# Second-half low parts of the kernel1 exponentials moved from the Vector engine to GpSimd, with one semaphore for all sixteen and a reordered Vector tail

A Trainium2 kernel in raw Bass, reviewed for correctness before it was run.

## The reference

~~~python
import numpy as np
import jax
import jax.numpy as jnp
def _softmax(x, axis=-1):
    return jax.nn.softmax(x, axis=axis)
def _gelu(x):
    return jax.nn.gelu(x, approximate=True)
def _silu(x):
    return jax.nn.silu(x)
def _sigmoid(x):
    return jax.nn.sigmoid(x)
def _layernorm(x, axis=-1, eps=1e-05):
    m = jnp.mean(x, axis=axis, keepdims=True)
    v = jnp.var(x, axis=axis, keepdims=True)
    return (x - m) / jnp.sqrt(v + eps)
def _scatter_add(tgt, idx, src, axis=0):
    return tgt.at[idx].add(src)
def _segment_sum(src, seg, n):
    return jax.ops.segment_sum(src, seg, n)
kernel_name = 'mk_sandwich_d1_jaxref_r4_7f2b18'
def setup_inputs(seed: int=0):
    np.random.seed(seed)
    _w = jnp.asarray
    def _L0_attn_setup():
        import jax, jax.numpy as jnp
        import numpy as np
        B, N, DIM = (4, 1024, 256)
        H, M = (16, 64)
        HD = DIM // H
        def iterative_inv(mat, n_iter=6):
            m = mat.shape[-1]
            I = jnp.eye(m, dtype=mat.dtype)
            K = mat
            denom = jnp.max(jnp.sum(K, axis=-2), axis=-1)[:, :, None, None]
            V = jnp.swapaxes(K, -1, -2) / denom
            for _ in range(n_iter):
                KV = jnp.matmul(K, V)
                V = jnp.matmul(0.25 * V, 13 * I - jnp.matmul(KV, 15 * I - jnp.matmul(KV, 7 * I - KV)))
            return V
        def _reference_tuple_inner(x, w_qkv, w_proj):
            b, n, c = x.shape
            qkv = (x @ w_qkv).reshape(b, n, 3, H, HD)
            qkv = jnp.transpose(qkv, (2, 0, 3, 1, 4))
            Q, K, V = (qkv[0], qkv[1], qkv[2])
            Q = Q / jnp.asarray(HD ** 0.5, dtype=Q.dtype)
            Q_l = Q.reshape(b, H, M, n // M, HD).mean(axis=-2)
            K_l = K.reshape(b, H, M, n // M, HD).mean(axis=-2)
            kernel1 = jax.nn.softmax(jnp.einsum('bhnd,bhmd->bhnm', Q, K_l), axis=-1)
            kernel2 = jax.nn.softmax(jnp.einsum('bhmd,bhkd->bhmk', Q_l, K_l), axis=-1)
            kernel3 = jax.nn.softmax(jnp.einsum('bhmd,bhnd->bhmn', Q_l, K), axis=-1)
            SV = jnp.matmul(jnp.matmul(kernel1, iterative_inv(kernel2)), jnp.matmul(kernel3, V))
            SV = jnp.transpose(SV, (0, 2, 1, 3)).reshape(b, n, c)
            out = SV @ w_proj
            return (out, SV)
        key = jax.random.key(seed)
        k1, k2, k3 = jax.random.split(key, 3)
        x = jax.random.normal(k1, (B, N, DIM), dtype=jnp.float32)
        w_qkv = jax.random.normal(k2, (DIM, 3 * DIM), dtype=jnp.float32) * 0.02
        w_proj = jax.random.normal(k3, (DIM, DIM), dtype=jnp.float32) * 0.02
        return {'x': x, 'w_qkv': w_qkv, 'w_proj': w_proj}
    _L0_attn_in = _L0_attn_setup()
    def _L0_ffn_setup():
        import jax, jax.numpy as jnp
        import numpy as np
        E = 8
        D = 256
        DO = 256
        R = 64
        H = 64
        B, T = (8, 512)
        key = jax.random.key(seed)
        ks = jax.random.split(key, 12)
        s = lambda k, shape, fan: jax.random.normal(k, shape, jnp.float32) / np.sqrt(fan)
        return {'x': jax.random.normal(ks[0], (B, T, D), jnp.float32), 'W_base': s(ks[1], (D, DO), D), 'b_base': jnp.zeros((DO,), jnp.float32), 'Wd1': s(ks[2], (E, D, H), D), 'bd1': jnp.zeros((E, H), jnp.float32), 'Wd2': s(ks[3], (E, H, D), H), 'bd2': jnp.zeros((E, D), jnp.float32), 'Wa_down': s(ks[4], (E, D, R), D), 'ba_down': jnp.zeros((E, R), jnp.float32), 'Wa_up': s(ks[5], (E, R, DO), R), 'ba_up': jnp.zeros((E, DO), jnp.float32)}
    _L0_ffn_in = _L0_ffn_setup()
    _d = {'L0_attn_x': _L0_attn_in['x'], 'L0_attn_w_qkv': _L0_attn_in['w_qkv'], 'L0_attn_w_proj': _L0_attn_in['w_proj'], 'L0_ffn_W_base': _L0_ffn_in['W_base'], 'L0_ffn_b_base': _L0_ffn_in['b_base'], 'L0_ffn_Wd1': _L0_ffn_in['Wd1'], 'L0_ffn_bd1': _L0_ffn_in['bd1'], 'L0_ffn_Wd2': _L0_ffn_in['Wd2'], 'L0_ffn_bd2': _L0_ffn_in['bd2'], 'L0_ffn_Wa_down': _L0_ffn_in['Wa_down'], 'L0_ffn_ba_down': _L0_ffn_in['ba_down'], 'L0_ffn_Wa_up': _L0_ffn_in['Wa_up'], 'L0_ffn_ba_up': _L0_ffn_in['ba_up']}
    _x0 = _d['L0_attn_x']
    _d['L0_attn_x'] = jax.random.normal(jax.random.fold_in(jax.random.key(seed), 1), (16, 1024, 256), dtype=_x0.dtype)
    del _x0
    return _d
def reference(L0_attn_x, L0_attn_w_qkv, L0_attn_w_proj, L0_ffn_W_base, L0_ffn_b_base, L0_ffn_Wd1, L0_ffn_bd1, L0_ffn_Wd2, L0_ffn_bd2, L0_ffn_Wa_down, L0_ffn_ba_down, L0_ffn_Wa_up, L0_ffn_ba_up):
    def _L0_attn_ref(x, w_qkv, w_proj):
        import jax, jax.numpy as jnp
        import numpy as np
        B, N, DIM = (4, 1024, 256)
        H, M = (16, 64)
        HD = DIM // H
        def iterative_inv(mat, n_iter=6):
            m = mat.shape[-1]
            I = jnp.eye(m, dtype=mat.dtype)
            K = mat
            denom = jnp.max(jnp.sum(K, axis=-2), axis=-1)[:, :, None, None]
            V = jnp.swapaxes(K, -1, -2) / denom
            for _ in range(n_iter):
                KV = jnp.matmul(K, V)
                V = jnp.matmul(0.25 * V, 13 * I - jnp.matmul(KV, 15 * I - jnp.matmul(KV, 7 * I - KV)))
            return V
        def _reference_tuple_inner(x, w_qkv, w_proj):
            b, n, c = x.shape
            qkv = (x @ w_qkv).reshape(b, n, 3, H, HD)
            qkv = jnp.transpose(qkv, (2, 0, 3, 1, 4))
            Q, K, V = (qkv[0], qkv[1], qkv[2])
            Q = Q / jnp.asarray(HD ** 0.5, dtype=Q.dtype)
            Q_l = Q.reshape(b, H, M, n // M, HD).mean(axis=-2)
            K_l = K.reshape(b, H, M, n // M, HD).mean(axis=-2)
            kernel1 = jax.nn.softmax(jnp.einsum('bhnd,bhmd->bhnm', Q, K_l), axis=-1)
            kernel2 = jax.nn.softmax(jnp.einsum('bhmd,bhkd->bhmk', Q_l, K_l), axis=-1)
            kernel3 = jax.nn.softmax(jnp.einsum('bhmd,bhnd->bhmn', Q_l, K), axis=-1)
            SV = jnp.matmul(jnp.matmul(kernel1, iterative_inv(kernel2)), jnp.matmul(kernel3, V))
            SV = jnp.transpose(SV, (0, 2, 1, 3)).reshape(b, n, c)
            out = SV @ w_proj
            return (out, SV)
        return _reference_tuple_inner(x, w_qkv, w_proj)[0]
    def _L0_ffn_ref(x, W_base, b_base, Wd1, bd1, Wd2, bd2, Wa_down, ba_down, Wa_up, ba_up):
        import jax, jax.numpy as jnp
        import numpy as np
        E = 8
        D = 256
        DO = 256
        R = 64
        H = 64
        B, T = (8, 512)
        base = jnp.einsum('btd,do->bto', x, W_base) + b_base
        h = jax.nn.relu(jnp.einsum('btd,edh->ebth', x, Wd1) + bd1[:, None, None, :])
        recon = jnp.einsum('ebth,ehd->ebtd', h, Wd2) + bd2[:, None, None, :]
        losses = jnp.mean((recon - x[None]) ** 2, axis=(2, 3))
        idx = jnp.argmin(losses, axis=0)
        a = jax.nn.relu(jnp.einsum('btd,bdr->btr', x, Wa_down[idx]) + ba_down[idx][:, None, :])
        adapter_out = jnp.einsum('btr,bro->bto', a, Wa_up[idx]) + ba_up[idx][:, None, :]
        return base + adapter_out
    x = L0_attn_x
    x = x + _layernorm(_L0_attn_ref(_layernorm(x, axis=-1), L0_attn_w_qkv, L0_attn_w_proj), axis=-1)
    x = x + _layernorm(_L0_ffn_ref(_layernorm(x, axis=-1), L0_ffn_W_base, L0_ffn_b_base, L0_ffn_Wd1, L0_ffn_bd1, L0_ffn_Wd2, L0_ffn_bd2, L0_ffn_Wa_down, L0_ffn_ba_down, L0_ffn_Wa_up, L0_ffn_ba_up), axis=-1)
    return x
_drawn_inputs = setup_inputs
def setup_inputs(seed=0):
    import zlib
    import numpy as np
    out = dict(_drawn_inputs(seed))
    spreads = {'L0_ffn_b_base': (0.0, 0.1),
     'L0_ffn_bd1': (0.0, 0.1),
     'L0_ffn_bd2': (0.0, 0.1),
     'L0_ffn_ba_down': (0.0, 0.1),
     'L0_ffn_ba_up': (0.0, 0.1)}
    factors = {}
    for name, (base, spread) in spreads.items():
        noise = np.random.default_rng([zlib.crc32(name.encode()), seed]).standard_normal(out[name].shape)
        drawn = base * np.exp(spread * noise) if base else spread * noise
        out[name] = jnp.asarray(drawn.astype(out[name].dtype))
    for name, factor in factors.items():
        out[name] = (out[name] * factor).astype(out[name].dtype)
    return out
~~~

## The kernel before

This version passed the check below.

Parts that the change does not touch are left out, as marked.

~~~python
from contextlib import ExitStack
import concourse.bass as bass
from concourse import mybir
F32 = mybir.dt.float32
F16 = mybir.dt.float16
U32 = mybir.dt.uint32
ALU = mybir.AluOpType
ACT = mybir.ActivationFunctionType
AX = mybir.AxisListType
class Signal:
    def __init__(self, sem, per_batch, unit=1):
        self.sem, self.per_batch, self.unit = sem, per_batch, unit
    def at(self, batch, events):
        return (batch * self.per_batch + events) * self.unit
def first(batch):
    return isinstance(batch, int) and batch == 0
def sandwich_kernel(nc, x, w_qkv, w_proj, W_base, b_base, Wd1, bd1, Wd2, bd2, Wa_down, ba_down, Wa_up, ba_up, out):
    B, N, C = x.shape
    P = 128
    T = N // P
    KC = C // P
    HEADS, M = 16, 64
    D = C // HEADS
    PAIRS = HEADS // 2
    GROUP = N // M
    NE, _, HID = Wd1.shape
    EP = NE // 2
    EH = NE * HID
    HALF = N // 2
    EPS = 1e-5
    TINY = 1e-15
    FOLD = 128.0
    XA = M + D
    HD2 = 2 * D
    GP = P // HD2
    GR = P + C + P
    ESLOTS = 8
    SHIFT = 1.0
    SVS = 0.25
    ctx = ExitStack()
    with ctx:
        def sb(name, shape, dt=F32):
            return ctx.enter_context(nc.sbuf_tensor(name, shape, dt))
        def sig(name, per_batch, unit=1):
            return Signal(ctx.enter_context(nc.semaphore(name)), per_batch, unit)
# ... lines 46 to 88 left out
        QS = sb("QS", [P, PAIRS, N], F16)
        KS = sb("KS", [P, PAIRS, N], F16)
# ... lines 91 to 94 left out
        LB = sb("LB", [P, 2, 2, 2, P], F16)
        LC = sb("LC", [P, 2, 2, M], F16)
        V = sb("V", [P, T, PAIRS, HD2])
        E = sb("E", [P, ESLOTS, HALF])
# ... lines 99 to 112 left out
        X = sb("X", [P, PAIRS, XA])
# ... lines 114 to 119 left out
        Z = sb("Z", [P, 3, PAIRS, D])
# ... lines 121 to 124 left out
        H = sb("H", [P, 2, T, EH], F16)
# ... lines 126 to 137 left out
        ringA = [ctx.enter_context(nc.psum_tensor(f"ringA{i}", [P, 512], F32)) for i in range(3)]
        ringF = [ctx.enter_context(nc.psum_tensor(f"ringF{i}", [P, 512], F32)) for i in range(2)]
        NS = [ctx.enter_context(nc.psum_tensor(f"NS{i}", [P, 512], F32)) for i in range(2)]
        KV = ctx.enter_context(nc.psum_tensor("KV", [P, 512], F32))
        USES_A = ([("pk", k) for k in range(4)] + [("kl", 0), ("ql", 0)] + [("pv", k) for k in range(2)]
# ... lines 143 to 148 left out
        USES_A += [("f1", 0)]
        USES_A += [("s1", k) for k in range(8)] + [("ss", 1)] + [("s1", k) for k in range(8, 16)]
        USES_A += [("pr", 0), ("pr", 1), ("pl", 0), ("pr", 2), ("pr", 3)]
        AHEAD = ("pl",)
        USES_F = ([("xs", 0)] + [("h", k) for k in range(T)] + [("gr", k) for k in range(EP)] + [("ls", 0)]
# ... lines 154 to 169 left out
        def last_reader(b, kind, k):
            uses, n = (USES_A, 3) if (kind, k) in USES_A else (USES_F, 2)
            at = uses.index((kind, k))
            if kind in AHEAD:
# ... lines 174 to 179 left out
            kind, k = uses[at - n]
            return freed[kind], b + 1 if kind in AHEAD else b, k + 1
        s_load = sig("weights_loaded", 1, 16)
        s_qkv = sig("qkv_weights_loaded", 1, 16)
# ... lines 184 to 191 left out
        s_apart = ctx.enter_context(nc.semaphore("apart"))
# ... lines 193 to 215 left out
        m3_step = sig("m3_step", 4)
        f3T = sig("f3T", 1)
        fold3 = sig("fold3", 1, 16)
        m1_step = sig("m1_step", 3)
        f1T = sig("f1T", 1)
        fold1 = sig("fold1", 1, 16)
        kv_full = sig("kv_full", 2 * T)
        w_done = sig("w_done", 3)
        wt_full = sig("wt_full", 1)
        ns_full = sig("ns_full", 4 * 5)
        ns_b = sig("ns_b", 2 * 5)
        ns_t = sig("ns_t", 2 * 5)
        ns_x = sig("ns_x", 2 * 5)
        ns_g = sig("ns_g", 5)
        u_done = sig("u_done", 1)
        th_full = sig("th_full", 4)
        th_done = sig("th_done", 4)
        y_step = sig("y_step", 2)
        e1_lo = sig("e1_low_first", 8)
        e1_lo2 = sig("e1_low_second", 8)
        sv_hi = sig("sv_hi", 4)
        sv_lo = sig("sv_lo", 4)
        ao_done = sig("ao_done", T)
        x1_done = sig("x1_done", 2)
        xn2 = sig("xn2", T)
        x2hi = sig("x2hi", 2)
        x2lo = sig("x2lo", 2)
        x2t_in = [sig(f"x2_transposed{g}", 1, 16) for g in range(2)]
        h_hi = sig("h_hi", T)
        x2s = sig("x2s", 4)
        ax = sig("ax", 1)
        rt = sig("route", 2)
        sel = sig("selected", 3)
        hid_done = sig("hid_done", 2)
        yn = sig("y_normed", T)
        y_done = sig("y_done", 2)
        chan = lambda w: w.rearrange("(k p) n -> p k n", p=P)
        wtmp = E[:, :, :].rearrange("p a n -> p (a n)")
# ... lines 254 to 281 left out
        N_LOADS = 1 + KC * 2 + 1 + 1 + 6
        block = ctx.enter_context(nc.Block())
        POOL_FOLD = 3
        POOL_EARLY = 16
        POOL_ATTN = 21
        POOL_CONSTS = 34
        POOL_PROJ = POOL_CONSTS + 3
        POOL_DONE = POOL_CONSTS + 17
        DVE_QKV_MAX = 2
        DVE_QKV_ROWS = 4
        DVE_QKV = 12
        DVE_FFN_SUMS = 14
        DVE_FFN_MAX = 15
        DVE_FFN_ROWS = 17
        DVE_FFN_SCALES = 22
# ... lines 297 to 300 left out
        def _(sp):
# ... lines 302 to 327 left out
            def residual(b):
                if not first(b):
                    sp.wait_ge(y_done.sem, y_done.at(b - 1, 2))
                    sp.sem_inc(s_apart, 1)
                else:
                    sp.wait_ge(s_setpe.sem, 4)
                sp.dma_start(xres[:, :, :], tok(x[b, :, :])).then_inc(x_res.sem, 16)
# ... lines 335 to 363 left out
            def body(b, more):
# ... lines 365 to 370 left out
                for j in range(4):
# ... lines 372 to 379 left out
                    S = KS if j < 2 else QS
                    for q in range(4):
                        if j == 2 and q == 2 and not first(b):
                            transposes2(b - 1)
                        for a, part in enumerate((0, 1, 0)):
                            sp.dma_start(S[32 * a:32 * a + 32, 4 * (j % 2) + q, :],
                                         stage[32 * q:32 * q + 32, j % 2, part, :]).then_inc(stk[j].sem, 16)
                sp.wait_ge(freed["f1"].sem, freed["f1"].at(b, 1))
                sp.sem_inc(s_apart, 1)
# ... lines 389 to 403 left out
        def _(pool):
# ... lines 405 to 446 left out
            def ffn_weights():
                pool.wait_ge(s_set.sem, DVE_FFN_SCALES)
                dn = lambda k: f_dn[:, k, :].rearrange("p (e h) -> p e h", e=NE)
                for src, col, hi, lo in ((f_proj, 4, wproj[:, 0, :, :], wproj[:, 1, :, :]), (f_d1, 1, wd1[:, 0, :, :], wd1[:, 1, :, :]), (f_base, 2, wbase[:, 0, :, :], wbase[:, 1, :, :]),
# ... lines 451 to 453 left out
                    step(pool.tensor_copy(hi, src))
                    step(pool.tensor_tensor(lo, src, hi, ALU.subtract))
                    if col == 4:
                        assert made[0] == POOL_PROJ
# ... lines 458 to 461 left out
            def inverse_std(b, i, eps):
# ... lines 463 to 473 left out
                if i == 2:
                    ins = pool.tensor_scalar(nmr[:, i, :], vtmp[:, i, :], -1.0, SHIFT, ALU.mult, ALU.add)
                else:
                    ins = pool.tensor_scalar(nmr[:, i, :], vtmp[:, i, :], -1.0, None, ALU.mult)
                ins.then_inc(rs_done[i].sem, 1)
# ... lines 479 to 482 left out
            G = T // 2
            def norm1(b):
                inverse_std(b, 0, eps_ln)
                for g in range(2):
                    if g:
                        pool.wait_ge(xhi.sem, xhi.at(b, 1))
                        pool.sem_inc(s_apart, 1)
                        pool.wait_ge(xlo.sem, xlo.at(b, 1))
                        pool.sem_inc(s_apart, 1)
                    else:
                        if not first(b):
                            pool.wait_ge(xhi.sem, xhi.at(b - 1, 2))
                            pool.sem_inc(s_apart, 1)
                        if b >= 2:
                            pool.wait_ge(sv_lo.sem, sv_lo.at(b - 2, 4))
                            pool.sem_inc(s_apart, 1)
                    for t in range(G):
                        ins = affine_norm(xtmp[:, t, :], xin[:, g * G + t, :], 0, g * G + t)
                    ins.then_inc(xn1.sem, 1)
                    pool.wait_ge(xhi.sem, xhi.at(b, g + 1))
                    pool.sem_inc(s_apart, 1)
                    pool.tensor_tensor(xin16[:, g * G:(g + 1) * G, C:2 * C], xtmp[:, :, :],
                                       xin16[:, g * G:(g + 1) * G, 0:C], ALU.subtract).then_inc(xlo.sem, 1)
            def exponentials1_lo(b):
                for k in range(ESLOTS):
                    pool.wait_ge(freed["s1"].sem, freed["s1"].at(b, k + 1))
                    pool.sem_inc(s_apart, 1)
                    pool.tensor_tensor(E1[:, k, 1, :], E1f[:, k % 2, :], E1[:, k, 0, :], ALU.subtract).then_inc(e1_lo.sem, 1)
            def attn_residual(b):
                inverse_std(b, 1, eps_attn)
                for t in range(T):
                    ins = affine_norm(ao[:, t, :], ao[:, t, :], 1, t)
                    ins.then_inc(ao_done.sem, 1)
            def norm2(b):
                inverse_std(b, 2, eps_ln)
                if not first(b):
                    pool.wait_ge(y_out.sem, y_out.at(b - 1, 1))
                    pool.sem_inc(s_apart, 1)
                for t in range(T):
                    affine_norm(yout[:, t, :], xres[:, t, :], 2, t).then_inc(xn2.sem, 1)
                for g in range(2):
                    pool.wait_ge(x2hi.sem, x2hi.at(b, g + 1))
                    pool.sem_inc(s_apart, 1)
                    pool.tensor_tensor(x16[:, g * G:(g + 1) * G, 1, :], yout[:, g * G:(g + 1) * G, :],
                                       x16[:, g * G:(g + 1) * G, 0, :], ALU.subtract).then_inc(x2lo.sem, 1)
            def ffn_residual(b):
                inverse_std(b, 3, eps_ffn)
                for t in range(T):
                    affine_norm(yout[:, t, :], yout[:, t, :], 3, t).then_inc(yn.sem, 1)
                for g in range(2):
                    pool.wait_ge(yn.sem, yn.at(b, (g + 1) * G))
                    pool.sem_inc(s_apart, 1)
                    pool.tensor_tensor(yout[:, g * G:(g + 1) * G, :], yout[:, g * G:(g + 1) * G, :],
                                       xres[:, g * G:(g + 1) * G, :], ALU.add).then_inc(y_done.sem, 1)
            def body(b, more):
                if not first(b):
                    norm2(b - 1)
                if more:
                    norm1(b + 1)
                exponentials1_lo(b)
                if first(b):
                    ffn_weights()
                else:
                    ffn_residual(b - 1)
                attn_residual(b)
# ... lines 548 to 557 left out
        def _(act):
            A = nc.scalar.activation
            act.wait_ge(s_setp.sem, POOL_FOLD)
            A(KS[0:2 * PAIRS, :, :], fsel.unsqueeze(2).to_broadcast([2 * PAIRS, PAIRS, N]), ACT.Copy).then_inc(s_fold.sem, 1)
            def take(b, kind, k):
                act.wait_ge(full[kind].sem, full[kind].at(b, k + 1))
                return bank(kind, k)
            def halves1(b, groups):
                for g in groups:
                    act.wait_ge(xn1.sem, xn1.at(b, g + 1))
                    A(xin16[:, 4 * g:4 * g + 4, 0:C], xtmp[:, :, :], ACT.Copy).then_inc(xhi.sem, 1)
            def pooled(b):
                A(xlT[:, 0, :, :], take(b, "pl", 0)[:, 0:P].rearrange("p (k m) -> p k m", k=KC), ACT.Copy)\
                    .then_inc(xl_hi.sem, 1)
            def staged(b, js):
                for j in js:
                    if j >= 2:
                        act.wait_ge(stk[j - 2].sem, stk[j - 2].at(b, 12))
                    for h in range(2):
                        k = 2 * j + h
# ... lines 578 to 600 left out
            def kernel2_exp(b):
                act.wait_ge(k2.sem, k2.at(b, 2))
                A(K2c[:, :, :], K2c[:, :, :], ACT.Exp, scale=score_scale[:, 0:1]).then_inc(k2e.sem, 1)
            def kernel2_transposed(b):
                for q in range(2):
                    act.wait_ge(k2t_full.sem, k2t_full.at(b, q + 1))
                    A(K2Tc[:, 4 * q:4 * q + 4, :], NS[1 - q][:, 0:4 * M].rearrange("p (a m) -> p a m", a=4), ACT.Copy)\
                        .then_inc(k2t_blk.sem, 1)
            def fold_rows3(b):
                A(F3T[:, :], take(b, "f3", 0)[0:2 * PAIRS, :].bitcast(F16)[:, 0:P], ACT.Copy).then_inc(freed["f3"].sem, 1)
            def fold_rows1(b):
                A(F1T, take(b, "f1", 0)[0:4 * PAIRS, :].bitcast(F16), ACT.Copy).then_inc(freed["f1"].sem, 1)
            def exp3(b, k):
                ps = take(b, "s3", k)
                if k >= ESLOTS:
                    act.wait_ge(kv_full.sem, kv_full.at(b, k - ESLOTS + 1))
                A(E[:, k % ESLOTS, :], ps[:, :], ACT.Exp, scale=score_scale[:, 0:1]).then_inc(freed["s3"].sem, 1)
            def exp1(b, k):
                ps = take(b, "s1", k)
                if k == 0:
                    act.wait_ge(kv_full.sem, kv_full.at(b, 2 * T))
                if k >= ESLOTS:
                    act.wait_ge(full["sv"].sem, full["sv"].at(b, (k - ESLOTS) // GP + 1))
                if k >= ESLOTS + 2:
                    act.wait_ge(e1_lo2.sem, e1_lo2.at(b, k - ESLOTS - 1))
                elif k >= 2:
                    act.wait_ge(e1_lo.sem, e1_lo.at(b, k - 1))
                elif not first(b):
                    act.wait_ge(e1_lo2.sem, e1_lo2.at(b - 1, ESLOTS))
                A(E1[:, k % ESLOTS, 0, :], ps[:, :], ACT.Exp, scale=score_scale[:, 0:1])
                A(E1f[:, k % 2, :], ps[:, :], ACT.Exp, scale=score_scale[:, 0:1]).then_inc(freed["s1"].sem, 1)
            def attended_hi(b, i):
                act.wait_ge(freed["sv"].sem, freed["sv"].at(b, i + 1))
                A(stage[:, i % 2, 0, (i // 2) * HALF:(i // 2 + 1) * HALF], xsv[:, i % 2, :], ACT.Copy).then_inc(sv_hi.sem, 1)
            def ns_copy(b, k):
                for q in range(2):
                    act.wait_ge(ns_b.sem, ns_b.at(b, 2 * k + q + 1))
                    A(T1[:, 4 * q:4 * q + 4, :], NS[q][:, 0:4 * XA].rearrange("p (a n) -> p a n", a=4), ACT.Copy)\
                        .then_inc(ns_t.sem, 1)
            def attn_out(b, ks):
                for k in ks:
                    A(ao[:, 2 * k:2 * k + 2, :], take(b, "pr", k)[:, :].rearrange("p (t c) -> p t c", t=2), ACT.Copy)\
                        .then_inc(freed["pr"].sem, 1)
            def halves2(b, groups):
                if not first(b):
                    act.wait_ge(full["gr"].sem, full["gr"].at(b - 1, EP))
                for g in groups:
                    act.wait_ge(xn2.sem, xn2.at(b, 4 * g + 4))
                    A(x16[:, 4 * g:4 * g + 4, 0, :], yout[:, 4 * g:4 * g + 4, :], ACT.Copy).then_inc(x2hi.sem, 1)
            def sums2(b):
# ... lines 651 to 653 left out
            def adapter(b):
                for k in range(2):
                    if k == 0:
                        act.wait_ge(sel.sem, sel.at(b, 3))
                    A(hid[0:HID, k * HALF:(k + 1) * HALF], take(b, "dn", k)[0:HID, :], ACT.Relu,
                      scale=scale_w[0:HID, 3:4], bias=bsel[:, 0:1]).then_inc(freed["dn"].sem, 1)
# ... lines 660 to 662 left out
            def ffn_reduction():
                act.wait_ge(s_set.sem, DVE_FFN_SCALES)
                act.wait_ge(s_setp.sem, POOL_CONSTS)
                for e in range(2):
                    rows = slice(e * HID, (e + 1) * HID)
# ... lines 668 to 670 left out
                for e in range(2):
# ... lines 672 to 674 left out
                    A(R2[rows, :, P + C + e * HID:P + C + (e + 1) * HID], blocks, ACT.Identity, scale=hid_sc[rows, 3:4])
                act.wait_ge(s_red.sem, 1)
                A(rcol[:, :], rcol[:, :], ACT.Identity, scale=hid_sc[:, 2:3]).then_inc(s_red.sem, 1)
                act.wait_ge(s_red.sem, 2)
                for q in range(EP):
                    ins = A(R2[:, q, P:P + C], f_w2[:, q, :], ACT.Identity, scale=hid_sc[:, 1:2], bias=rcol[:, q:q + 1])
                ins.then_inc(s_red.sem, 1)
            def body(b, more):
                ffn = not first(b)
                staged(b, (0, 1))
# ... lines 685 to 709 left out
                for k in range(5):
# ... lines 711 to 713 left out
                    if first(b) and k == 0:
                        act.wait_ge(s_setpe.sem, 1)
                        for c in range(KC):
                            A(f_w2T[:, c, :, :], ringF[c][:, :].rearrange("p (q n) -> p q n", q=EP), ACT.Copy).then_inc(s_w2t.sem, 1)
# ... lines 718 to 720 left out
                    if k == 3:
                        exp1(b, 6)
                        exp1(b, 7)
                    if more and k < 2:
                        halves1(b + 1, (k,))
                if ffn:
                    for k in range(4):
                        ffn_out(b - 1, k)
                if first(b):
                    ffn_reduction()
                for k in range(ESLOTS, 2 * ESLOTS):
                    exp1(b, k)
                    if k in (9, 11):
# ... lines 734 to 756 left out
        def _(pe):
            MM = nc.tensor.matmul
            TR = nc.tensor.transpose
            made = [0]
            def ffn_weights(part):
                if part == 0:
                    pe.wait_ge(s_load.sem, 16 * N_LOADS)
# ... lines 764 to 803 left out
            PASSES = ((0, 0), (1, 0), (0, 1))
# ... lines 805 to 943 left out
            def scores3(b, k):
# ... lines 945 to 948 left out
                rows = 96 + 2 * PAIRS
                for j in range(GP):
                    p = g * GP + j
                    ins = MM(ps[:, j * P:(j + 1) * P], KS[0:rows, p, t * P:(t + 1) * P], QlB[0:rows, p, :], start=True, stop=True)
                done(ins, "s3")
            def sum_values(b, k):
# ... lines 955 to 960 left out
                for i in range(2):
                    for j in range(GP):
                        p = g * GP + j
                        ins = MM(KV[32 * j:32 * j + 32, (2 * g + i) * P:(2 * g + i + 1) * P], onesf[:, :] if i else V[:, t, p, :],
                                 E[:, k % ESLOTS, j * P:(j + 1) * P], start=t == 0 and i == 0, stop=t == T - 1,
                                 skip_group_check=True)
                ins.then_inc(kv_full.sem, 1)
# ... lines 968 to 972 left out
            def scores1(b, k):
                p, h = k % PAIRS, k // PAIRS
                if k == 0:
                    pe.wait_ge(fold1.sem, fold1.at(b, 1))
                ps = get(b, "s1", k)
                done(MM(ps[:, :], KlB[:, p, :], QS[:, p, h * HALF:(h + 1) * HALF], start=True, stop=True), "s1")
            def ns_first(b, k):
                if k == 0:
# ... lines 981 to 995 left out
            def thin(b, i, with_ffn):
                if i == 0:
                    pe.wait_ge(ns_x.sem, ns_x.at(b, 10))
                else:
                    pe.wait_ge(th_done.sem, th_done.at(b, i))
                left = K2c if i == 3 else X[:, :, 0:M]
                for p in range(PAIRS):
                    ins = halves(NS[i % 2][:, p * D:(p + 1) * D], left,
                                 lambda r, e, p: X[r, p, M:XA] if i == 0 else Z[r, i - 1, p, :], p)
                ins.then_inc(th_full.sem, 1)
                if with_ffn:
                    ffn(b - 1, i)
            def tiled(dst, passes, left, i):
                for n, (a, c) in enumerate(passes):
                    for j in range(GP):
                        ins = MM(dst[32 * j:32 * j + 32, :], left(a, j), E1[:, (GP * i + j) % ESLOTS, c, :],
                                 start=n == 0, stop=n == len(passes) - 1)
                return ins
            def sum_exponentials(b, i):
                if i < 2:
                    pe.wait_ge(e1_lo.sem, e1_lo.at(b, GP * (i + 1)))
                else:
                    pe.wait_ge(e1_lo2.sem, e1_lo2.at(b, GP * (i - 1)))
                if i == 2:
                    pe.wait_ge(freed["ss"].sem, freed["ss"].at(b, 1))
                if i == 3:
                    pe.wait_ge(freed["sv"].sem, freed["sv"].at(b, 2))
                done(tiled(bank("ss", i), ((0, 0), (0, 1)), lambda a, j: sel16[:, :], i), "ss")
            def attend(b, i):
                if i == 0:
                    pe.wait_ge(th_done.sem, th_done.at(b, 4))
                if i == 2:
                    pe.wait_ge(freed["sv"].sem, freed["sv"].at(b, 1))
                if i == 3:
                    pe.wait_ge(freed["ss"].sem, freed["ss"].at(b, 3))
                done(tiled(bank("sv", i), PASSES, lambda a, j: Yblk[:, a, (i % 2) * GP + j, :], i), "sv")
            def output_projection(b, ks):
                for k in ks:
                    if k == 0 and first(b):
                        pe.wait_ge(s_setp.sem, POOL_PROJ)
                    if k % 2 == 0:
# ... lines 1037 to 1043 left out
            def channel_sums(b):
# ... lines 1045 to 1047 left out
                for k in range(KC):
                    n = 0
                    for t in range(T):
                        for part in range(2):
                            ins = MM(ps[:, k:k + 1], x16[:, t, part, k * P:(k + 1) * P], ones16[:, 0:1],
                                     start=n == 0, stop=n == 2 * T - 1)
                            n += 1
# ... lines 1055 to 1067 left out
            def gram(b, q, tiles):
                if q == 0 and 0 in tiles:
                    pe.wait_ge(freed["h"].sem, freed["h"].at(b, T))
                ps = get(b, "gr", q) if 0 in tiles else bank("gr", q)
                own = slice(q * P, (q + 1) * P)
                for t in tiles:
# ... lines 1074 to 1095 left out
            def ffn_bank(b, k):
                if k:
                    get(b, "ff", k)
                else:
                    pe.wait_ge(freed["dn"].sem, freed["dn"].at(b, 2))
            def ffn_part(b, k, i, part):
                t = 2 * k + i
                reg = bank("ff", k)[:, i * C:(i + 1) * C]
                for n in range(2 * part, 2 * part + 2):
                    kc, (a, c) = n // 3, PASSES[n % 3]
                    if n < 3 * KC:
                        MM(reg, x2T[:, t, a, kc, :], wbase[:, c, kc, :], start=n == 0, stop=False)
                    elif n == 3 * KC:
                        ins = MM(reg, hid[:, t * P:(t + 1) * P], usel[:, :], start=False, stop=True)
                        if i == 1:
                            done(ins, "ff")
            def ffn(b, k):
                ffn_bank(b, k)
                for i in range(2):
                    for part in range(4):
                        ffn_part(b, k, i, part)
            def body(b, more):
                ffn_too = not first(b)
                project(b)
# ... lines 1120 to 1220 left out
        def _(dve):
            V_ = nc.vector
# ... lines 1223 to 1318 left out
            def pooled(b):
                dve.wait_ge(xl_hi.sem, xl_hi.at(b, 1))
                V_.tensor_tensor(xlT[:, 1, :, :], take(b, "pl", 0)[:, 0:P].rearrange("p (k m) -> p k m", k=KC),
                                 xlT[:, 0, :, :], ALU.subtract).then_inc(freed["pl"].sem, 1)
            def staged(b, ks):
                for k in ks:
# ... lines 1325 to 1327 left out
                    V_.tensor_tensor(stage[:, j % 2, 1, cols], bank("pk", k)[:, :], stage[:, j % 2, 0, cols],
                                     ALU.subtract).then_inc(freed["pk"].sem, 1)
            def landmarks(b):
                for n, kind in enumerate(("kl", "ql")):
# ... lines 1332 to 1341 left out
            def kernel2_softmax(b):
# ... lines 1343 to 1345 left out
                dve.wait_ge(k2.sem, k2.at(b, 1))
                V_.tensor_tensor(K2c[:, :, :], s2, bcast(st2[:, 0, :], M), ALU.subtract).then_inc(k2.sem, 1)
            def kernel2_normalise(b):
                dve.wait_ge(k2e.sem, k2e.at(b, 1))
# ... lines 1350 to 1371 left out
            def fold3_rows(b):
# ... lines 1373 to 1378 left out
                dve.wait_ge(m3_step.sem, m3_step.at(b, 3))
                V_.tensor_tensor(F3[:, :, 1], nm3[:, 1, :], F3[:, :, 0], ALU.subtract).then_inc(m3_step.sem, 1)
            def maxima1(b, k):
                h, t = k // T, k % T
                V_.reduce_max(mx1[:, t, 8 * h:8 * h + 8], take(b, "m1", k)[:, :].rearrange("p (a m) -> p a m", a=8), AX.X)\
                    .then_inc(freed["m1"].sem, 1)
            def fold1_rows(b):
# ... lines 1386 to 1390 left out
                F = flat(F1[:, :, :, :])
                V_.tensor_copy(F[:, :, 0:2], flat(nm1[:, :, :, :])).then_inc(m1_step.sem, 1)
                dve.wait_ge(m1_step.sem, m1_step.at(b, 2))
                V_.tensor_tensor(F[:, :, 2:4], flat(nm1[:, :, :, :]), F[:, :, 0:2], ALU.subtract).then_inc(m1_step.sem, 1)
            def values_normalise(b):
                dve.wait_ge(kv_full.sem, kv_full.at(b, 2 * T))
# ... lines 1397 to 1405 left out
            def ns_linear(b, k):
                if k:
                    dve.wait_ge(ns_x.sem, ns_x.at(b, 2 * k))
                else:
                    dve.wait_ge(a0_done.sem, a0_done.at(b, 1))
                V_.scalar_tensor_tensor(out=G7[:, :, :], in0=X[:, :, 0:M], scalar=1.75,
                                        in1=eye_ns[:, :].unsqueeze(1).to_broadcast([P, PAIRS, M]),
                                        op0=ALU.mult, op1=ALU.subtract).then_inc(ns_g.sem, 1)
            def thin_start(b):
                dve.wait_ge(ns_x.sem, ns_x.at(b, 10))
# ... lines 1416 to 1429 left out
            def thin(b, i):
                dve.wait_ge(th_full.sem, th_full.at(b, i + 1))
                ps = NS[i % 2][:, 0:PAIRS * D].rearrange("p (a d) -> p a d", a=PAIRS)
                if i < 2:
                    V_.scalar_tensor_tensor(out=Z[:, i, :, :], in0=X[:, :, M:XA], scalar=(7.0, 15.0)[i], in1=ps,
                                            op0=ALU.mult, op1=ALU.subtract).then_inc(th_done.sem, 1)
                elif i == 2:
                    dve.wait_ge(u_done.sem, u_done.at(b, 1))
                    V_.scalar_tensor_tensor(out=Z[:, 2, :, :], in0=ps, scalar=-0.25, in1=u325[:, :, :],
                                            op0=ALU.mult, op1=ALU.add).then_inc(th_done.sem, 1)
                else:
                    Yf = Z[:, 0, :, :]
                    V_.scalar_tensor_tensor(out=Yf, in0=ps, scalar=SVS, in1=bcast(cinv[:, :], D),
# ... lines 1443 to 1449 left out
                    for e in range(2):
                        rows, cols = slice(e * M, (e + 1) * M), slice(e * D, (e + 1) * D)
                        ins = V_.tensor_tensor(Yblk[rows, 1, :, cols], Yf[rows, :, :], Yblk[rows, 0, :, cols], ALU.subtract)
                    ins.then_inc(th_done.sem, 1)
            def invert_sums(b, i, part, more):
                cols = slice(part * HALF // 2, (part + 1) * HALF // 2)
                if part == 0:
                    if i == 0 and more:
                        dve.wait_ge(xlo.sem, xlo.at(b + 1, 2))
                    dve.wait_ge(full["ss"].sem, full["ss"].at(b, i + 1))
                ins = V_.reciprocal(xsv[:, i % 2, cols], bank("ss", i)[:, cols])
                if part:
                    ins.then_inc(freed["ss"].sem, 1)
            def attended(b, i):
                dve.wait_ge(freed["ss"].sem, freed["ss"].at(b, i + 1))
                V_.tensor_tensor(xsv[:, i % 2, :], xsv[:, i % 2, :], take(b, "sv", i)[:, :], ALU.mult).then_inc(freed["sv"].sem, 1)
            def attended_lo(b, i):
                dve.wait_ge(sv_hi.sem, sv_hi.at(b, i + 1))
                half = slice((i // 2) * HALF, (i // 2 + 1) * HALF)
                V_.tensor_tensor(stage[:, i % 2, 1, half], xsv[:, i % 2, :], stage[:, i % 2, 0, half], ALU.subtract)\
                    .then_inc(sv_lo.sem, 1)
            def exponentials1_lo(b, k):
                dve.wait_ge(freed["s1"].sem, freed["s1"].at(b, k + 1))
                V_.tensor_tensor(E1[:, k % ESLOTS, 1, :], E1f[:, k % 2, :], E1[:, k % ESLOTS, 0, :], ALU.subtract)\
                    .then_inc(e1_lo2.sem, 1)
            def hidden(b, t):
                dve.wait_ge(h_hi.sem, h_hi.at(b, t + 1))
                V_.scalar_tensor_tensor(out=H[:, 1, t, :], in0=bank("h", t)[:, :], scalar=0.0, in1=H[:, 0, t, :],
                                        op0=ALU.max, op1=ALU.subtract).then_inc(freed["h"].sem, 1)
            def sum_of_squares(b):
                dve.wait_ge(rs_done[2].sem, rs_done[2].at(b, 2))
                V_.tensor_tensor(x2c[:, 0, :], mv[:, 2, :, 1], rstd[:, 2, :], ALU.mult).then_inc(x2s.sem, 1)
                dve.wait_ge(x2s.sem, x2s.at(b, 1))
                V_.tensor_tensor(x2c[:, 1, :], x2c[:, 0, :], rstd[:, 2, :], ALU.mult).then_inc(x2s.sem, 1)
                dve.wait_ge(x2s.sem, x2s.at(b, 2))
                V_.reduce_sum(x2col[:, 0:1], x2c[:, 1, :], AX.X).then_inc(x2s.sem, 1)
                dve.wait_ge(x2s.sem, x2s.at(b, 3))
                V_.tensor_scalar(x2col[:, 1:2], x2col[:, 0:1], float(C), None, ALU.mult).then_inc(x2s.sem, 1)
            def gram(b, q):
                if q == 0:
                    if not first(b):
                        dve.wait_ge(freed["gr"].sem, freed["gr"].at(b - 1, EP))
                else:
                    dve.wait_ge(freed["gr"].sem, freed["gr"].at(b, q))
                if first(b) and q == 0:
# ... lines 1495 to 1503 left out
            def route(b):
                V_.scalar_tensor_tensor(out=negl[:, :], in0=take(b, "ls", 0)[0:1, 0:NE], scalar=-1.0, in1=b2sq[:, :],
                                        op0=ALU.mult, op1=ALU.subtract).then_inc(freed["ls"].sem, 1)
                dve.wait_ge(freed["ls"].sem, freed["ls"].at(b, 1))
                dve.sem_inc(s_apart, 1)
# ... lines 1509 to 1521 left out
            def body(b, more):
# ... lines 1523 to 1540 left out
                for k in range(16):
# ... lines 1542 to 1546 left out
                    if k == 2:
                        kernel2_normalise(b)
                    if more and k in (1, 3, 5, 7):
                        token_statistics(b + 1, 0, xin, x_in, T, range(k - 1, k + 1))
                    if more and k == 8:
                        aggregate(b + 1, 0)
                    if k == 8:
# ... lines 1554 to 1565 left out
                for k in range(5):
# ... lines 1567 to 1570 left out
                    if k < 4:
                        ns_linear(b, k + 1)
                        if ffn and k < 3:
                            gram(b - 1, k + 1)
                            if k == 2:
                                losses(b - 1)
                        elif ffn:
                            route(b - 1)
                        if first(b) and k == 1:
                            ffn_sums()
                        if first(b) and k == 2:
                            ffn_rows()
                        if first(b) and k == 3:
                            ffn_scales()
                thin_start(b)
                for i in range(4):
                    thin(b, i)
                    if i == 0:
                        invert_sums(b, 0, 0, more)
                        invert_sums(b, 0, 1, more)
                    if i in (1, 2):
                        invert_sums(b, 1, i - 1, more)
                    if ffn:
                        token_statistics(b - 1, 3, yout, freed["ff"], 2, range(2 * i, 2 * i + 2))
                    if ffn and i == 3:
                        aggregate(b - 1, 3)
                attended(b, 0)
                exponentials1_lo(b, 8)
                exponentials1_lo(b, 9)
                attended_lo(b, 0)
                attended(b, 1)
                exponentials1_lo(b, 10)
                exponentials1_lo(b, 11)
                attended_lo(b, 1)
                exponentials1_lo(b, 12)
                invert_sums(b, 2, 0, more)
                exponentials1_lo(b, 13)
                invert_sums(b, 2, 1, more)
                exponentials1_lo(b, 14)
                exponentials1_lo(b, 15)
                attended(b, 2)
                invert_sums(b, 3, 0, more)
                attended_lo(b, 2)
                invert_sums(b, 3, 1, more)
                attended(b, 3)
                attended_lo(b, 3)
                if more:
                    pooled(b + 1)
                statistics(b, 1, ao, freed["pr"], 2)
            pooled(0)
            body(0, True)
            body(1, True)
            for b in range(2, B - 1):
                body(b, True)
            body(B - 1, False)
            attn_residual(B - 1)
            statistics(B - 1, 2, xres, x1_done, 4)
            for t in range(T):
# ... lines 1629 to 1635 left out
_INS = ['L0_attn_x', 'L0_attn_w_qkv', 'L0_attn_w_proj', 'L0_ffn_W_base', 'L0_ffn_b_base', 'L0_ffn_Wd1', 'L0_ffn_bd1',
        'L0_ffn_Wd2', 'L0_ffn_bd2', 'L0_ffn_Wa_down', 'L0_ffn_ba_down', 'L0_ffn_Wa_up', 'L0_ffn_ba_up']
_OUTS = [((16, 1024, 256), 'float32')]
def kernel(**inputs):
# ... lines 1640 to 1645 left out
    for name in _INS:
        a = _np.ascontiguousarray(inputs[name])
        arrays[f"in_{name}_dram"] = a
        args.append(nc.dram_tensor(f"in_{name}_dram", a.shape, _mybir.dt.from_np(a.dtype), kind="ExternalInput").ap())
    for i, (shape, dtype) in enumerate(_OUTS):
        dt = _mybir.dt.from_np(_np.dtype(dtype))
        args.append(nc.dram_tensor(f"out_{i}_dram", shape, dt, kind="ExternalOutput").ap())
# ... lines 1653 to 1657 left out
~~~

## The change

The fp16 low halves of the sixteen kernel1 exponential tiles were split, the first eight on GpSimd and the last eight on the Vector engine, with one semaphore for each half. This version computes all sixteen on GpSimd and counts them on a single `e1_lo` with sixteen events per batch. The ScalarE and TensorE waits collapse to one form. The Vector engine's tail then holds reciprocals, normalisation and the low halves of the attended values, with `attended(b, 1)` issued before `attended_lo(b, 0)`.

~~~diff
--- before.py
+++ after.py
@@ -230,10 +230,9 @@
         u_done = sig("u_done", 1)
         th_full = sig("th_full", 4)
         th_done = sig("th_done", 4)
         y_step = sig("y_step", 2)
-        e1_lo = sig("e1_low_first", 8)
-        e1_lo2 = sig("e1_low_second", 8)
+        e1_lo = sig("e1_low", 2 * ESLOTS)
         sv_hi = sig("sv_hi", 4)
         sv_lo = sig("sv_lo", 4)
         ao_done = sig("ao_done", T)
         x1_done = sig("x1_done", 2)
@@ -503,12 +502,12 @@
                     pool.sem_inc(s_apart, 1)
                     pool.tensor_tensor(xin16[:, g * G:(g + 1) * G, C:2 * C], xtmp[:, :, :],
                                        xin16[:, g * G:(g + 1) * G, 0:C], ALU.subtract).then_inc(xlo.sem, 1)
             def exponentials1_lo(b):
-                for k in range(ESLOTS):
+                for k in range(2 * ESLOTS):
                     pool.wait_ge(freed["s1"].sem, freed["s1"].at(b, k + 1))
                     pool.sem_inc(s_apart, 1)
-                    pool.tensor_tensor(E1[:, k, 1, :], E1f[:, k % 2, :], E1[:, k, 0, :], ALU.subtract).then_inc(e1_lo.sem, 1)
+                    pool.tensor_tensor(E1[:, k % ESLOTS, 1, :], E1f[:, k % 2, :], E1[:, k % ESLOTS, 0, :], ALU.subtract).then_inc(e1_lo.sem, 1)
             def attn_residual(b):
                 inverse_std(b, 1, eps_attn)
                 for t in range(T):
                     ins = affine_norm(ao[:, t, :], ao[:, t, :], 1, t)
@@ -620,14 +619,12 @@
                 if k == 0:
                     act.wait_ge(kv_full.sem, kv_full.at(b, 2 * T))
                 if k >= ESLOTS:
                     act.wait_ge(full["sv"].sem, full["sv"].at(b, (k - ESLOTS) // GP + 1))
-                if k >= ESLOTS + 2:
-                    act.wait_ge(e1_lo2.sem, e1_lo2.at(b, k - ESLOTS - 1))
-                elif k >= 2:
+                if k >= 2:
                     act.wait_ge(e1_lo.sem, e1_lo.at(b, k - 1))
                 elif not first(b):
-                    act.wait_ge(e1_lo2.sem, e1_lo2.at(b - 1, ESLOTS))
+                    act.wait_ge(e1_lo.sem, e1_lo.at(b - 1, 2 * ESLOTS))
                 A(E1[:, k % ESLOTS, 0, :], ps[:, :], ACT.Exp, scale=score_scale[:, 0:1])
                 A(E1f[:, k % 2, :], ps[:, :], ACT.Exp, scale=score_scale[:, 0:1]).then_inc(freed["s1"].sem, 1)
             def attended_hi(b, i):
                 act.wait_ge(freed["sv"].sem, freed["sv"].at(b, i + 1))
@@ -1011,12 +1008,9 @@
                         ins = MM(dst[32 * j:32 * j + 32, :], left(a, j), E1[:, (GP * i + j) % ESLOTS, c, :],
                                  start=n == 0, stop=n == len(passes) - 1)
                 return ins
             def sum_exponentials(b, i):
-                if i < 2:
-                    pe.wait_ge(e1_lo.sem, e1_lo.at(b, GP * (i + 1)))
-                else:
-                    pe.wait_ge(e1_lo2.sem, e1_lo2.at(b, GP * (i - 1)))
+                pe.wait_ge(e1_lo.sem, e1_lo.at(b, GP * (i + 1)))
                 if i == 2:
                     pe.wait_ge(freed["ss"].sem, freed["ss"].at(b, 1))
                 if i == 3:
                     pe.wait_ge(freed["sv"].sem, freed["sv"].at(b, 2))
@@ -1467,12 +1461,8 @@
                 dve.wait_ge(sv_hi.sem, sv_hi.at(b, i + 1))
                 half = slice((i // 2) * HALF, (i // 2 + 1) * HALF)
                 V_.tensor_tensor(stage[:, i % 2, 1, half], xsv[:, i % 2, :], stage[:, i % 2, 0, half], ALU.subtract)\
                     .then_inc(sv_lo.sem, 1)
-            def exponentials1_lo(b, k):
-                dve.wait_ge(freed["s1"].sem, freed["s1"].at(b, k + 1))
-                V_.tensor_tensor(E1[:, k % ESLOTS, 1, :], E1f[:, k % 2, :], E1[:, k % ESLOTS, 0, :], ALU.subtract)\
-                    .then_inc(e1_lo2.sem, 1)
             def hidden(b, t):
                 dve.wait_ge(h_hi.sem, h_hi.at(b, t + 1))
                 V_.scalar_tensor_tensor(out=H[:, 1, t, :], in0=bank("h", t)[:, :], scalar=0.0, in1=H[:, 0, t, :],
                                         op0=ALU.max, op1=ALU.subtract).then_inc(freed["h"].sem, 1)
@@ -1594,21 +1584,13 @@
                         token_statistics(b - 1, 3, yout, freed["ff"], 2, range(2 * i, 2 * i + 2))
                     if ffn and i == 3:
                         aggregate(b - 1, 3)
                 attended(b, 0)
-                exponentials1_lo(b, 8)
-                exponentials1_lo(b, 9)
+                attended(b, 1)
                 attended_lo(b, 0)
-                attended(b, 1)
-                exponentials1_lo(b, 10)
-                exponentials1_lo(b, 11)
                 attended_lo(b, 1)
-                exponentials1_lo(b, 12)
-                invert_sums(b, 2, 0, more)
-                exponentials1_lo(b, 13)
-                invert_sums(b, 2, 1, more)
-                exponentials1_lo(b, 14)
-                exponentials1_lo(b, 15)
+                for part in range(2):
+                    invert_sums(b, 2, part, more)
                 attended(b, 2)
                 invert_sums(b, 3, 0, more)
                 attended_lo(b, 2)
                 invert_sums(b, 3, 1, more)
~~~

## The check

The check is the build for the chip, then a run in the instruction-level simulator with its race detector on. The run must end, and the outputs must be finite and agree with the reference within bounds. The ways it can end:

A. it passes
B. a data race: two accesses to the same memory (SBUF, PSUM or DRAM) that nothing orders, a PSUM bank conflict among them
C. a semaphore race: a wait that different increments can meet, or an increment or clear that is not ordered with a wait and can change what the wait sees
D. deadlock or hang: instructions wait on each other for ever, whether the build finds the cycle, the simulator stops, or the run times out
E. NaN or inf turns up in an output or on the way
F. wrong values: finite, but they differ from the reference by more than the check allows
G. a read of memory that was never written or still holds another tile's data, or an access out of bounds
H. the build refuses the kernel: no space, an operand or instruction that the hardware rules do not allow, or a check of the builder such as low-precision accumulation
I. the chip stops the program with an error

## The review, before the run

**Counts on `e1_lo`.** GpSimd is the only engine that increments it, 16 times per batch, which matches `sig("e1_low", 2 * ESLOTS)`.
- `exp1(b, k)` for k ≥ 2 waits for k−1 events. Tile k−2, the last reader of `E1f[:, k % 2, :]`, is then finished. The old second-half wait `k - ESLOTS - 1` named the same tile.
- k = 0 and 1 wait for all 16 of batch b−1.
- `sum_exponentials` waits for 4, 8, 12 and 16. `attend(i)` relies on the matching sum ahead of it on TensorE.

**Reuse of `E1` slots.** For k = 8..11 ScalarE waits for sv event 1, and for k = 12..15 for event 2, before it overwrites the high half. GpSimd writes the low half only after `freed["s1"]` k+1, so it is behind TensorE's reads through ScalarE. This is the wait that the Vector engine used before. The GpSimd low write of tile k−8 reaches its write of tile k through sum, attend and ScalarE.

**Deadlock, batch ≥ 1.** GpSimd now stays in `exponentials1_lo(b)` until `exp1(b, 15)`, so `ffn_residual(b - 1)` and `y_done` come later.
- `exp1(b, 15)` needs `scores1`, `attend(b, 0)` and `attend(b, 1)`, and the Vector thin steps.
- The Vector wait `xlo.at(b + 1, 2)` is met by `norm1(b + 1)`, which precedes the exponentials on GpSimd.
- `y_done(b - 1)` gates the reload of `xres`. `aggregate(b - 1, 3)` already put that after the thin steps, so the SP queue holds nothing behind it that the exponentials need.

**Deadlock, batch 0.** `ffn_weights()` now runs after tile 15.
- ScalarE's `ffn_reduction` precedes `exp1(0, 8)` but of GpSimd it waits only for `POOL_CONSTS` (34), which is reached before `ffn_weights`; the assert on `POOL_PROJ` (34 + 3) agrees.
- `POOL_PROJ` is awaited in `output_projection`. `USES_A` places `pr` after all sixteen `s1`, so there is no cycle.

**Ring and banks.** `s1` 10 reuses the bank of `ss` 1, which is freed inside the thin loop. `ss` 2, `ss` 3, `sv` 2 and `sv` 3 keep their explicit freed waits. `attended(b, 1)` needs only `attend(b, 1)`, and hoisting it releases `sv` 2 earlier.

**Least trusted place: `xsv[:, 0, :]` in the Vector tail.** `attended_lo(b, 0)` reads it, and `invert_sums(b, 2, 0)` overwrites it.
- The ScalarE read in `attended_hi(b, 0)` is closed by `sv_hi` event 1.
- The Vector engine's own read used to be closed by a semaphore path as well. `attended_lo(b, 0)` preceded `attended(b, 1)`, which released `freed["sv"]` 2, then `attended_hi(b, 1)`, then `sv_hi` 2, which `attended_lo(b, 1)` awaits.
- After the swap `attended(b, 1)` comes first, so that path no longer covers the read. What remains is program order on one in-order engine, with `attended_lo(b, 1)` in between.
- This is a write after a read, and the earlier instruction streams its input first. The Trainium skill's VectorE page measures same-engine trouble for read-after-write, not for this direction.
- A strict detector could still object. `norm1` waits for its own `xlo.at(b, 1)` before it rewrites `xtmp`, which hints at such caution.
- `xsv[:, 1, :]` is safe: `attended(b, 2)` waits for `freed["ss"]` 3 before `invert_sums(b, 3, 0)`.

**Lost Vector knowledge.** The Vector engine no longer waits on `freed["s1"]`. `attended(b, 3)` still learns of tile 15 through sv 4, `sum_exponentials(b, 3)`, `e1_lo` 16 and GpSimd.

**Read after write in the tail.** `invert_sums(b, 2, 0)` and `(b, 2, 1)` are now adjacent, and `attended(b, 2)` waits for the event on part 1. That is the pattern already used for i = 0.

**Numerics and build.** GpSimd already did this subtraction with these dtypes for the first eight tiles, and every operand is in SBUF. No visible use of `e1_lo2` remains.

Chances: A 0.60, B 0.27, C 0.02, D 0.06, E 0.01, F 0.01, G 0.01, H 0.02, I 0.00.

Forecast: A.

## The result

The version failed with a data race.

~~~text
RaceCondition: Single-core race (core 0)
WRITE(xtmp) without proper synchronization with prior op READ(xtmp) which is DVE instruction #182, but this WRITE is only synchronized with DVE instructions through #181.
Prior Instruction I-30819 : DVE TensorTensor wait:S[sv_hi]>=1 out=[dt.float16@stage_set+1024:[[4096, 128], [1, 512]]] in=[dt.float32@xtmp_set:[[1024, 128], [1, 512]], dt.float16@stage_set:[[4096, 128], [1, 512]]] op=AluOpType.subtract  update:S[sv_lo]++1
Current Instruction I-30823 : DVE Reciprocal wait:S[full_ss]>=3 out=[dt.float32@xtmp_set:[[1024, 128], [1, 256]]] in=[dt.float32@KV_set:[[512, 128], [1, 256]]] 
~~~

## The repair

A later version passed the same check. Against the failing version:

~~~diff
--- before.py
+++ after.py
@@ -1444,18 +1444,20 @@
                     for e in range(2):
                         rows, cols = slice(e * M, (e + 1) * M), slice(e * D, (e + 1) * D)
                         ins = V_.tensor_tensor(Yblk[rows, 1, :, cols], Yf[rows, :, :], Yblk[rows, 0, :, cols], ALU.subtract)
                     ins.then_inc(th_done.sem, 1)
             def invert_sums(b, i, part, more):
                 cols = slice(part * HALF // 2, (part + 1) * HALF // 2)
                 if part == 0:
                     if i == 0 and more:
                         dve.wait_ge(xlo.sem, xlo.at(b + 1, 2))
+                    if i >= 2:
+                        dve.wait_ge(sv_lo.sem, sv_lo.at(b, i - 1))
                     dve.wait_ge(full["ss"].sem, full["ss"].at(b, i + 1))
                 ins = V_.reciprocal(xsv[:, i % 2, cols], bank("ss", i)[:, cols])
                 if part:
                     ins.then_inc(freed["ss"].sem, 1)
             def attended(b, i):
                 dve.wait_ge(freed["ss"].sem, freed["ss"].at(b, i + 1))
                 V_.tensor_tensor(xsv[:, i % 2, :], xsv[:, i % 2, :], take(b, "sv", i)[:, :], ALU.mult).then_inc(freed["sv"].sem, 1)
             def attended_lo(b, i):
                 dve.wait_ge(sv_hi.sem, sv_hi.at(b, i + 1))
~~~

## Why

**The two accesses.** The prior instruction waits on `S[sv_hi]>=1`, reads `xtmp_set` and updates `sv_lo`. That is `attended_lo(b, 0)` in batch 0, reading all 512 columns of `xsv[:, 0, :]`. The current one is a `Reciprocal` waiting on `S[full_ss]>=3`. That is `invert_sums(b, 2, 0, more)` in batch 0 (i + 1 = 3, part 0), writing columns 0 to 255 of the same `xsv[:, 0, :]`. Both are on the Vector engine, the read first in program order. It is a write after a read, and 256 columns overlap.

**What the Vector engine had waited for.** The failing tail is `attended(b, 0)`, `attended(b, 1)`, `attended_lo(b, 0)`, `attended_lo(b, 1)`, then the reciprocals of i = 2.
- `attended_lo(b, 1)` waits for `sv_hi` 2. ScalarE raises that in `attended_hi(b, 1)` after `freed["sv"]` 2, which `attended(b, 1)` raises.
- That proves the Vector engine complete through `attended(b, 1)`, one instruction before the read. The tool's #181 against #182 fits this, if its numbers follow issue order.
- The `full["ss"]` 3 wait adds nothing later in the visible code. `sum_exponentials(b, 2)` waits for `e1_lo` 12 and `freed["ss"]` 1. Tile 11 waits for sv event 1. None of these waits on `sv_lo`.

So only program order lay between read and write, and the detector does not accept that.

**Why the version before passed.** The read was covered by at least three paths in the visible code.
- `attended_lo(b, 0)` came before `attended(b, 1)`. The `sv_hi` 2 wait therefore reached past it.
- `exponentials1_lo(b, 12)` on the Vector engine waited for `freed["s1"]` 13, hence for `exp1(b, 12)`. That waited for `e1_lo2` event 12 − 8 − 1 = 3, raised by `exponentials1_lo(b, 10)`, which also came after `attended_lo(b, 0)`.
- The write's own `full["ss"]` 3 wait covered it too: `sum_exponentials(b, 2)` on TensorE waited for `e1_lo2` event 4 × (2 − 1) = 4, raised on the Vector engine by `exponentials1_lo(b, 11)`, later still than `attended_lo(b, 0)`.

The swap removed the first path, and moving the low halves to GpSimd removed the other two. By this reading either edit alone would have left at least one path standing; not run.

**The repair.** The lines that act are `if i >= 2:` and `dve.wait_ge(sv_lo.sem, sv_lo.at(b, i - 1))`. For i = 2 the wait is for `sv_lo` event 1, which `attended_lo(b, 0)` raises on completion. The reciprocal cannot start until the read is done. This is a real ordering on the exact reader, not a way of silencing the report. It cannot deadlock, because the increment comes from an earlier instruction of the same queue. Part 1 comes later in that queue and inherits the wait.

For i = 3 the same line waits for `sv_lo` 2. It has nothing to do with this message. `attended(b, 2)` already waits for `freed["ss"]` 3, raised after `attended_lo(b, 1)` on the same engine, so `xsv[:, 1, :]` was covered. It looks redundant; a version with the wait at i = 2 only was not run.

Restoring `attended_lo(b, 0)` ahead of `attended(b, 1)` should also close it; not run.

**What stays open.** The run stopped at its first race, so it says nothing of later places in the failing version. The pass of the later version shows that, with the added waits in place, nothing else in the change fails this check. Whether any value in the failing version was wrong is not shown.

## On a chip

Harm on a chip is unlikely but not settled. The reader comes first on one in-order engine, and another 512-column instruction stands between it and the write. The Trainium skill's VectorE page measures stale data between two instructions of the engine only for a read after write, and nothing shown measures the reverse direction.

## The review in hindsight

The review found the exact place and chose another letter. It named `xsv[:, 0, :]`, the reader `attended_lo(b, 0)`, the writer `invert_sums(b, 2, 0)` and the lost path through `sv_hi` 2. It gave B 0.27.

The step that went wrong is "What remains is program order on one in-order engine, with `attended_lo(b, 1)` in between." It let the likely behaviour of the hardware answer for the detector, though the check is the detector. The code held the evidence, and the review cited it: `norm1` on GpSimd waits for its own `xlo.at(b, 1)` before it rewrites `xtmp`, a same-engine write after read guarded by a semaphore. Its own proof that `xsv[:, 1, :]` is safe also rested on a semaphore wait, not on program order. The same standard applied to slot 0 gives B.

A second gap is in "Lost Vector knowledge". It tested only `attended(b, 3)`, and did not ask what the removed Vector exponentials had proved for `invert_sums(b, 2, 0)`. The wait in `exponentials1_lo(b, 12)`, through `e1_lo2` 3, and the write's own `full["ss"]` 3 wait, through `e1_lo2` 4, were other paths that closed the read. Seeing all of them go would have made the absence plain. The counts and the deadlock analysis agree with the repaired version's pass.

## What to carry to other kernels

When instructions move off an engine or change places on it, list what their waits, and other engines' waits on their increments, proved about that engine's own earlier instructions, not only what they computed. For every buffer that the Vector engine's compute instructions read and later overwrite, find the wait or explicit drain that shows the read complete; this race detector does not take program order between two such instructions for a write after a read. Moving an instruction behind the one whose event came back through another engine can drop it out of cover by a single place. A wait on the reader's own completion event, put before the write, closed it here.
